# Moving three more second-convolution groups ahead of the B phase, with chunk 2 of the T tiles sharing a slot with chunk 1 instead of chunk 0

A Trainium2 kernel in raw Bass, reviewed for correctness before it was run.

## The reference

~~~python
import numpy as np
import jax
import jax.numpy as jnp
def _softmax(x, axis=-1):
    return jax.nn.softmax(x, axis=axis)
def _gelu(x):
    return jax.nn.gelu(x, approximate=True)
def _silu(x):
    return jax.nn.silu(x)
def _sigmoid(x):
    return jax.nn.sigmoid(x)
def _layernorm(x, axis=-1, eps=1e-5):
    m = jnp.mean(x, axis=axis, keepdims=True)
    v = jnp.var(x, axis=axis, keepdims=True)
    return (x - m) / jnp.sqrt(v + eps)
def _scatter_add(tgt, idx, src, axis=0):
    return tgt.at[idx].add(src)
def _segment_sum(src, seg, n):
    return jax.ops.segment_sum(src, seg, n)
kernel_name = 'mk_conv_preact_d2_conv_nchw512_6dc32e'
def setup_inputs(seed: int = 0):
    np.random.seed(seed)
    _w = jnp.asarray
    def _rec_inputs():
        import jax
        import jax.numpy as jnp
        _gk = jax.random.key(seed)
        x = -9.26e-05 + 0.9999 * jax.random.normal(jax.random.fold_in(_gk, 1), (32, 512, 48, 48), jnp.float32)
        return x
    x = _rec_inputs()
    def _L0_conv_setup():
        import jax, jax.numpy as jnp
        import numpy as np
        K = 3
        M = 4
        key = jax.random.key(seed)
        ks = jax.random.split(key, 10)
        N, C, H, W = (32, 512, 48, 48)
        Cm = C // M
        P = 512
        sc = 0.05
        x = jax.random.normal(ks[0], (N, C, H, W), jnp.float32)
        Wc = jax.random.normal(ks[1], (Cm, C), jnp.float32) * sc
        bc = jax.random.normal(ks[2], (Cm,), jnp.float32) * sc
        Wkk = jax.random.normal(ks[3], (K * K,), jnp.float32) * sc
        bkk = jax.random.normal(ks[4], (K * K,), jnp.float32) * sc
        Wck = jax.random.normal(ks[5], (Cm, 2), jnp.float32) * sc
        bck = jax.random.normal(ks[6], (Cm,), jnp.float32) * sc
        b_ad = jax.random.normal(ks[7], (Cm,), jnp.float32) * sc
        Wf = jax.random.normal(ks[8], (P, Cm), jnp.float32) * sc
        bf = jax.random.normal(ks[9], (P,), jnp.float32) * sc
        return {'x': x, 'Wc': Wc, 'bc': bc, 'Wkk': Wkk, 'bkk': bkk, 'Wck': Wck, 'bck': bck, 'b_ad': b_ad, 'Wf': Wf, 'bf': bf}
    _L0_conv_all = _L0_conv_setup()
    _L0_conv_in = {k: v for k, v in _L0_conv_all.items() if k in ('Wc', 'bc', 'Wkk', 'bkk', 'Wck', 'bck', 'b_ad', 'Wf', 'bf', )}
    del _L0_conv_all
    def _L1_conv_setup():
        import jax, jax.numpy as jnp
        import numpy as np
        key = jax.random.key(seed)
        k1, k2 = jax.random.split(key)
        B, Cin, Cout, K, H, W = (32, 16, 16, 3, 256, 256)
        x = jax.random.normal(k1, (1, B * Cin, H, W), dtype=jnp.float32)
        kernels = jax.random.normal(k2, (B * Cout, Cin, K, K), dtype=jnp.float32)
        return {'x': x, 'kernels': kernels, 'batch_size': B}
    _L1_conv_all = _L1_conv_setup()
    _L1_conv_in = {k: v for k, v in _L1_conv_all.items() if k in ('kernels', )}
    del _L1_conv_all
    return {
        "x": x,
        "L0_conv_Wc": _L0_conv_in["Wc"],
        "L0_conv_bc": _L0_conv_in["bc"],
        "L0_conv_Wkk": _L0_conv_in["Wkk"],
        "L0_conv_bkk": _L0_conv_in["bkk"],
        "L0_conv_Wck": _L0_conv_in["Wck"],
        "L0_conv_bck": _L0_conv_in["bck"],
        "L0_conv_b_ad": _L0_conv_in["b_ad"],
        "L0_conv_Wf": _L0_conv_in["Wf"],
        "L0_conv_bf": _L0_conv_in["bf"],
        "L1_conv_kernels": _L1_conv_in["kernels"],
    }
def reference(x, L0_conv_Wc, L0_conv_bc, L0_conv_Wkk, L0_conv_bkk, L0_conv_Wck, L0_conv_bck, L0_conv_b_ad, L0_conv_Wf, L0_conv_bf, L1_conv_kernels):
    import jax
    import jax.numpy as jnp
    def _L0_conv_ref(x, Wc, bc, Wkk, bkk, Wck, bck, b_ad, Wf, bf):
        import jax, jax.numpy as jnp
        import numpy as np
        K = 3
        M = 4
        N, C, H, W = x.shape
        Cm = Wc.shape[0]
        k = K
        pad = (k - 1) // 2
        f = jax.nn.relu(jnp.einsum('oc,nchw->nohw', Wc, x) + bc[None, :, None, None])
        gk1 = jax.nn.relu(jnp.mean(x, axis=(2, 3)) @ Wc.T + bc)
        g_kern = (gk1[:, :, None] * Wkk[None, None, :] + bkk[None, None, :]).reshape(N, Cm, k, k)
        xm = x.reshape(N, C, k, H // k, k, W // k).max(axis=(3, 5))
        sk = jax.nn.relu(jnp.einsum('oc,nckl->nokl', Wc, xm) + bc[None, :, None, None])
        gs = jnp.stack([g_kern, sk], axis=2)
        dynW = jax.nn.relu(jnp.einsum('oj,ncjkl->nockl', Wck, gs) + bck[None, :, None, None, None])
        def conv_one(fn, wn):
            return jax.lax.conv_general_dilated(fn[None], wn, window_strides=(1, 1), padding=[(pad, pad), (pad, pad)])[0]
        y = jax.vmap(conv_one)(f, dynW) + b_ad[None, :, None, None]
        out = jnp.einsum('oc,nchw->nohw', Wf, y) + bf[None, :, None, None]
        return out
    def _L1_conv_ref(x, kernels, batch_size):
        import jax, jax.numpy as jnp
        import numpy as np
        return jax.lax.conv_general_dilated(x, kernels, window_strides=(1, 1), padding='SAME', dimension_numbers=('NCHW', 'OIHW', 'NCHW'), feature_group_count=batch_size)
    def _gn(v, G=32, eps=1e-5):
        B_, C_, H_, W_ = v.shape
        g = v.reshape(B_, G, C_ // G, H_, W_)
        m = jnp.mean(g, axis=(2, 3, 4), keepdims=True)
        s = jnp.var(g, axis=(2, 3, 4), keepdims=True)
        return ((g - m) / jnp.sqrt(s + eps)).reshape(v.shape)
    def _ln_c(v, eps=1e-6):
        m = jnp.mean(v, axis=1, keepdims=True)
        s = jnp.var(v, axis=1, keepdims=True)
        return (v - m) / jnp.sqrt(s + eps)
    def _ln_t(v, eps=1e-5):
        m = jnp.mean(v, axis=-1, keepdims=True)
        s = jnp.var(v, axis=-1, keepdims=True)
        return (v - m) / jnp.sqrt(s + eps)
    def _to_tokens(v):
        B_, C_, H_, W_ = v.shape
        return v.reshape(B_, C_, H_ * W_).transpose(0, 2, 1)
    def _from_tokens(t, like):
        B_, C_, H_, W_ = like.shape
        return t.transpose(0, 2, 1).reshape(B_, C_, H_, W_)
    x = x + _L0_conv_ref(_gn(x), L0_conv_Wc, L0_conv_bc, L0_conv_Wkk, L0_conv_bkk, L0_conv_Wck, L0_conv_bck, L0_conv_b_ad, L0_conv_Wf, L0_conv_bf)
    x = x + _L1_conv_ref(_gn(x), L1_conv_kernels, 32)
    return x
_drawn_inputs = setup_inputs
def setup_inputs(seed=0):
    import zlib
    import numpy as np
    out = dict(_drawn_inputs(seed))
    spreads = {}
    factors = {'L0_conv_bc': 8.0,
     'L0_conv_Wkk': 64.0,
     'L0_conv_bkk': 27.782,
     'L0_conv_b_ad': 44.279,
     'L0_conv_bf': 24.515}
    for name, (base, spread) in spreads.items():
        noise = np.random.default_rng([zlib.crc32(name.encode()), seed]).standard_normal(out[name].shape)
        drawn = base * np.exp(spread * noise) if base else spread * noise
        out[name] = jnp.asarray(drawn.astype(out[name].dtype))
    for name, factor in factors.items():
        out[name] = (out[name] * factor).astype(out[name].dtype)
    return out
~~~

## The kernel before

This version passed the check below.

Parts that the change does not touch are left out, as marked.

~~~python
from contextlib import ExitStack
import concourse.bass as bass
from concourse import mybir
F32 = mybir.dt.float32
F32R = mybir.dt.float32r
F16 = mybir.dt.float16
ALU = mybir.AluOpType
ACT = mybir.ActivationFunctionType
AX = mybir.AxisListType
P = 128
N, C, H, W = 32, 512, 48, 48
Q = C // P
PX = H * W
CM = 128
TAPS = 9
GC = 16
GQ = P // GC
G = C // GC
OR_ = 6
IR = OR_ + 2
NB = H // OR_
M6 = OR_ * GC
BW = NB * W
ROW = 512
AT = 64
TILES = [(0, 10), (10, 10), (20, 10), (30, 10), (40, 8)]
NT = len(TILES)
X_TILES = ((0, 3), (3, NT))
MAXW = 480
UNITS = NT * Q
EPS = 1e-5
XSCALE = 256.0
WSCALE = 8192.0
XS_RING, HL_RING, U_RING = 5, 4, 2
C_BANKS = 3
C_AFTER = (2, 4, 6, 8)
D_FIRST = 13
EARLY = 3
LATE = {D_FIRST + 1: (0, 1), D_FIRST + 2: (2, 3)}
AT_X1_SUMS = D_FIRST + 2
AT_X1_MEANS = D_FIRST + 3
AT_SQUARES = (18, 20, 23, 26)
AT_X1_VARIANCES = 27
AT_SPREAD = AT_X1_VARIANCES + 1
AT_MEANS = D_FIRST + 4
AT_SUMS = (D_FIRST + 5, D_FIRST + 7)
AT_VARIANCES = D_FIRST + 6
AT_ROOT = D_FIRST + 9
AT_SCALED = D_FIRST + 9
AT_X_LOW = (28, 29, 30, 31)
AT_SCALES = 6
SQ_BLOCKS = ((0, 3), (3, 5), (5, 8))
SQUARES = Q * len(SQ_BLOCKS)
PREP_AT = (5, 6, 7, 8, 9, 11)
PREP_IN_B = (4, 2)
PREP_C = (0, 2, 3, 4, 3)
PREP_FIRST = (0, 0, 1, 2, 3)
DYN_LOW_AT = 10
STORE_AT = {20: 1, 28: 2}
TAIL_STORE_AT = {12: 0, 20: 1}
CELL = 16
BANDS = H // CELL
BAND = CELL * W
PIECES = Q * BANDS
assert 2 * PIECES == len(PREP_AT) + sum(PREP_IN_B) + sum(PREP_C) == Q * sum(PREP_FIRST)
STAGES = 4
HALF = BAND // 2
def row_parts(r0, rows):
    out, r = [], r0
    while r < r0 + rows:
        e = min(r0 + rows, (r // OR_ + 1) * OR_)
        out.append((r, e - r))
        r = e
    return out
PARTS = [row_parts(r0, rows) for r0, rows in TILES]
PART_SUM = [sum(len(p) for p in PARTS[:t]) for t in range(NT + 1)]
X1_OPS = Q * PART_SUM[NT]
def x1_count(t, c):
    return Q * PART_SUM[t] + (c + 1) * len(PARTS[t])
def partition_of(p):
    return GC * {0: 6, 7: 7}.get(p, p - 1)
CONSTS = 13
K_PARTS = 3
X1_DMAS = 16 * (Q + 2)
T_DMAS = 3
T_SLOT = [0, 1, 0, 2]
def build(nc, x, wct, bc, wkk, bkk, wck, bck, b_ad, wft, bf, kt, out):
    x_d = x.rearrange("n (q p) h w -> n q p (h w)", q=Q)
    scratch = nc.dram_tensor("x1_rows", (N, Q, OR_, P, ROW), F32, kind="Internal").ap()
    sc_w = scratch.rearrange("n q k p m -> n q p k m")
    sc_m = scratch.rearrange("n q k p m -> n k p q m")
    sc_k = scratch.rearrange("n q k (c j) m -> n q (k c) j m", j=GQ)
    with ExitStack() as ctx:
        def sb(name, shape, dt=F32):
            return ctx.enter_context(nc.sbuf_tensor(name, shape, dt))
        def bank(name):
            return ctx.enter_context(nc.psum_tensor(name, [P, 512], F32))
        def sem(name):
            return ctx.enter_context(nc.semaphore(name))
        xb = sb("xb", [P, Q, PX])
        x1b = sb("x1b", [P, Q, OR_, NB, W])
        mrow = sb("mrow", [P, Q, W])
        tb = sb("tb", [P, 3, GQ, NB, W])
        fh = sb("fh", [P, H + 2, W + 2], F32R)
        fl = sb("fl", [P, H + 2, W + 2], F32R)
        k_h = sb("k_h", [P, G, 3, M6], F16)
        k_l = sb("k_l", [P, G, 3, M6], F16)
        xs = sb("xs", [P, XS_RING, 2, MAXW], F32R)
        hl = sb("hl", [P, HL_RING, 2, NB, W + 2], F16)
        un = sb("un", [P, U_RING, NB, W])
        dynh = sb("dynh", [P, TAPS, CM], F32R)
        dynl = sb("dynl", [P, TAPS, CM], F32R)
        dtmp = sb("dtmp", [P, TAPS, CM])
        wc = sb("wc", [P, Q, CM])
        wch = sb("wch", [P, Q, CM], F32R)
        wcl = sb("wcl", [P, Q, CM], F32R)
        wfh = sb("wfh", [P, C], F32R)
        wfl = sb("wfl", [P, C], F32R)
        rows = sb("rows", [P, 3, CM])
        ind = sb("ind", [P, GC, GQ])
        ones = sb("ones", [P, P])
        bmat = sb("bmat", [P, CM], F32R)
        onesr = sb("onesr", [P, W], F32R)
        ind8 = sb("ind8", [P, GQ])
        bcc = sb("bcc", [P, 1])
        badc = sb("badc", [P, 1])
        bfc = sb("bfc", [P, Q])
        kk9 = sb("kk9", [P, 2, TAPS])
        eps = sb("eps", [P, 2])
        kout = sb("kout", [P, 4])
        bst = sb("bst", [P, Q, 2 * BANDS, 6])
        mv = sb("mv", [P, Q, 2])
        cent = sb("cent", [P, Q, TAPS + 1])
        mx = sb("mx", [P, Q, TAPS])
        negm = sb("negm", [P, Q])
        va = sb("va", [P, 6, Q])
        ggs = sb("ggs", [P, TAPS + 1])
        gk = sb("gk", [P, TAPS])
        sums = sb("sums", [P, Q, PART_SUM[NT]])
        nmean = sb("nmean", [P, Q])
        cen = sb("cen", [P, Q])
        m2 = sb("m2", [P, Q, len(SQ_BLOCKS)])
        vb = sb("vb", [P, 5, Q])
        spread = sb("spread", [P, 2, Q, GQ])
        vt = sb("vt", [P, 5, G])
        s_t = sb("s_t", [P, G])
        b_t = sb("b_t", [P, G])
        pac = [bank(f"pac{i}") for i in range(C_BANKS)]
        pb = [bank(f"pb{i}") for i in range(2)]
        pd = [bank(f"pd{i}") for i in range(2)]
        ps = bank("ps")
        const_in = sem("const_in")
        kt_in = sem("kt_in")
        x_first = [sem(f"x_first{c}") for c in range(Q)]
        x_in = [sem(f"x_in{i}") for i in range(2)]
        t_in = [sem(f"t_in{c}") for c in range(Q)]
        staged = [sem(f"staged{i}") for i in range(STAGES)]
        x1_out = sem("x1_out")
        stored = [sem(f"stored{c}") for c in range(Q)]
        pool_const = sem("pool_const")
        group_const = sem("group_const")
        bands_zero = sem("bands_zero")
        k_scaled = sem("k_scaled")
        k_hi = sem("k_hi")
        k_lo = sem("k_lo")
        kmax_all = sem("kmax_all")
        kmax_part = sem("kmax_part")
        vec_const = sem("vec_const")
        dve_const = sem("dve_const")
        dve_prep = sem("dve_prep")
        dve_dyn = sem("dve_dyn")
        dve_stat = sem("dve_stat")
        prep_done = sem("prep_done")
        stat_ready = sem("stat_ready")
        cent_done = sem("cent_done")
        dyn_sum = sem("dyn_sum")
        dyn_hi = sem("dyn_hi")
        stat_mm = sem("stat_mm")
        stat_mm2 = sem("stat_mm2")
        stat_ready2 = sem("stat_ready2")
        sd_done = sem("sd_done")
        sd2_done = sem("sd2_done")
        negm_done = sem("negm_done")
        wc_done = sem("wc_done")
        dyn_done = sem("dyn_done")
        st_done = sem("st_done")
        mrow_done = sem("mrow_done")
        nmean_done = sem("nmean_done")
        xs_hi = sem("xs_hi")
        xs_lo = sem("xs_lo")
        a_mm = sem("a_mm")
        f_hi = sem("f_hi")
        f_lo = sem("f_lo")
        b_mm = sem("b_mm")
        y_hi = sem("y_hi")
        y_lo = sem("y_lo")
        c_mm = sem("c_mm")
        x1_done = sem("x1_done")
        cen_done = sem("cen_done")
        sq_done = sem("sq_done")
        var_done = sem("var_done")
        u_done = sem("u_done")
        hl_hi = sem("hl_hi")
        hl_lo = sem("hl_lo")
        d_mm = sem("d_mm")
        out_done = sem("out_done")
        def f32(ap):
            return ap.bitcast(F32)
        wcs = dtmp[:, 0:Q, :]
        stage = tb[:, :, :, :, :].rearrange("p a j b w -> p (a j b w)").rearrange("p (g m) -> p g m", m=M6)
        stage_flat = tb[:, :, :, :, :].rearrange("p a j b w -> p (a j b w)")
        kh_flat = k_h[:, :, :, :].rearrange("p g t m -> p (g t m)")
        kl_flat = k_l[:, :, :, :].rearrange("p g t m -> p (g t m)")
        kt_once = un[:, :, :, :].rearrange("p a b w -> p (a b w)")[:, 0:kt.shape[0] * kt.shape[1] * kt.shape[2] // P]
        kt_flat = kt.rearrange("c g m -> (c g m)").rearrange("(p m) -> p m", p=P)
        def kernel_part(i):
            m = GQ * BW
            b = (2, 0, 1)[i]
            return stage_flat[:, b * m:(b + 1) * m], kh_flat[:, b * m:(b + 1) * m], kl_flat[:, b * m:(b + 1) * m]
        x_stage = stage_flat[:, 2 * GQ * BW:].rearrange("p (s m) -> p s m", s=STAGES)
        def t_slot(c):
            return tb[:, T_SLOT[c], :, :, :]
        def reached(eng, semaphore, value):
            if not isinstance(value, int) or value > 0:
                eng.wait_ge(semaphore, value)
        def images(eng, step, **first):
            step(0, d=False)
            step(1, **first)
            with nc.Fori(2, N - 1, engines=[eng.engine], hint_back_edge=True) as n:
                step(n)
            step(N - 1, more=False)
        block = ctx.enter_context(nc.Block())
        @block.sync
        def _(sp):
            def load_x(n, part):
                t0, t1 = X_TILES[part]
                sp.wait_ge(x1_done, (n - 1) * X1_OPS + Q * PART_SUM[t1])
                lo, hi = TILES[t0][0] * W, (TILES[t1 - 1][0] + TILES[t1 - 1][1]) * W
                for c in range(Q):
                    sp.dma_start(xb[:, c, lo:hi], x_d[n, c, :, lo:hi]).then_inc(x_in[part], 16)
            def stage_x(n, pieces):
                for i in pieces:
                    c, band = divmod(i, BANDS)
                    sp.wait_ge(prep_done, PIECES * n + i - STAGES + 1 if i >= STAGES else PIECES * n)
                    sp.dma_start(x_stage[:, i % STAGES, :], x_d[n, c, :, band * BAND:(band + 1) * BAND]).then_inc(staged[i % STAGES], 16)
            def write_x1(n):
                sp.wait_ge(x1_done, (n + 1) * X1_OPS)
                src = x1b[:, :, :, :, :].rearrange("p q k b w -> p q k (b w)")
                for c in range(Q):
                    sp.dma_start(sc_w[n, c, :, :, AT:AT + BW], src[:, c]).then_inc(x1_out, 16)
            def write_means(n):
                sp.wait_ge(mrow_done, n + 1)
                sp.dma_start(sc_m[n, 0, :, :, AT + BW:AT + BW + W], mrow[:, :, :]).then_inc(x1_out, 16)
                sp.dma_start(sc_m[n, OR_ - 1, :, :, AT - W:AT], mrow[:, :, :]).then_inc(x1_out, 16)
            def load_t(n, c):
                if c == 0:
                    sp.wait_ge(x1_out, (n + 1) * X1_DMAS)
                reached(sp, stored[{0: 2, 2: 0}.get(c, c)], (n + 1 if c == 2 else n) * 16)
                above, below = partition_of(0), partition_of(IR - 1)
                dst = t_slot(c).rearrange("p j b w -> p j (b w)")
                sp.dma_start(dst[0:M6], sc_k[n, c, :, :, AT:AT + BW]).then_inc(t_in[c], 16)
                sp.dma_start(dst[above:above + GC], sc_k[n, c, M6 - GC:M6, :, AT - W:AT - W + BW]).then_inc(t_in[c], 16)
                sp.dma_start(dst[below:below + GC], sc_k[n, c, 0:GC, :, AT + W:AT + W + BW]).then_inc(t_in[c], 16)
            def step(n, d=True, more=True):
                if more:
                    reached(sp, stored[3], (n - 1) * 16 if d else 0)
                    if not d:
                        sp.wait_ge(k_lo, 1)
                    stage_x(n + 1, range(STAGES + 2))
                if d:
                    load_t(n - 1, 2)
                if more:
                    stage_x(n + 1, range(STAGES + 2, PIECES))
                    load_x(n + 1, 0)
                    sp.wait_ge(prep_done, PIECES * (n + 2))
                if d:
                    load_t(n - 1, 3)
                write_x1(n)
                if more:
                    load_x(n + 1, 1)
                write_means(n)
                if not d:
                    sp.wait_ge(k_lo, K_PARTS)
                load_t(n, 0)
                load_t(n, 1)
            for c in range(Q):
                sp.dma_start(xb[:, c, :], x_d[0, c]).then_inc(x_first[c], 16)
            for dst, src in ((wc[:, :, :], wct), (dtmp[:, 0:4, :].rearrange("p a b -> p (a b)"), wft),
                             (rows[:, 0, :], wck[0].partition_broadcast(P)), (rows[:, 1, :], wck[1].partition_broadcast(P)),
                             (rows[:, 2, :], bck.partition_broadcast(P)), (kk9[:, 0, :], wkk.partition_broadcast(P)),
                             (kk9[:, 1, :], bkk.partition_broadcast(P)), (bcc[:, :], bc.rearrange("(p a) -> p a", a=1)),
                             (badc[:, :], b_ad.rearrange("(p a) -> p a", a=1)), (bfc[:, :], bf),
                             (dtmp[0:1, Q, :], bc.rearrange("(a p) -> a p", a=1)),
                             (dtmp[32:33, Q, :], bc.rearrange("(a p) -> a p", a=1)), (kt_once, kt_flat)):
                sp.dma_start(dst, src).then_inc(const_in, 16)
            sp.wait_ge(bands_zero, 1)
            for p in range(IR):
                lo, hi = max(0, p - 2), min(OR_ - 1, p)
                k, at = partition_of(p), 2 - p + lo
                sp.dma_start(stage[k:k + GC, :, lo * GC:(hi + 1) * GC],
                             kt[:, :, at * GC:(at + hi - lo + 1) * GC]).then_inc(kt_in, 16)
            images(sp, step)
            load_t(N - 1, 3)
            load_t(N - 1, 2)
            for c in range(Q):
                sp.wait_ge(stored[c], N * 16)
        @block.gpsimd
        def _(pool):
            pool.memset(stage, 0.0).then_inc(bands_zero, 1)
            pool.memset(ind[:, :, :], 1.0).then_inc(pool_const, 1)
            for n, sign in enumerate((1, -1)):
                pool.wait_ge(pool_const, n + 1)
                pool.affine_select(out=ind[:, :, :], in_=ind[:, :, :], compare_op=ALU.is_ge, fill=0.0, base=0,
                                   pattern=[[-sign * GQ, GC], [-sign, GQ]], channel_multiplier=sign).then_inc(pool_const, 1)
            pool.wait_ge(kmax_part, 1)
            pool.partition_all_reduce(kout[:, 1:2], kout[:, 0:1], P, bass.bass_isa.ReduceOp.max).then_inc(kmax_all, 1)
            for i in range(K_PARTS):
                pool.wait_ge(k_hi, i + 1)
                scaled, high, low = kernel_part(i)
                pool.tensor_tensor(low, scaled, high, ALU.subtract).then_inc(k_lo, 1)
            def d_groups(n, groups):
                for g in groups:
                    pool.wait_ge(hl_hi, n * G + g + 1)
                    pool.tensor_tensor(hl[:, g % HL_RING, 1, :, 1:W + 1], un[:, g % U_RING], hl[:, g % HL_RING, 0, :, 1:W + 1],
                                       ALU.subtract).then_inc(hl_lo, 1)
            def step(n, d=True, more=True):
                if d:
                    d_groups(n - 1, range(G))
            images(pool, step)
            d_groups(N - 1, range(G))
        @block.scalar
        def _(act):
            def d_groups(n, groups):
                for g in groups:
                    if g % GQ == 0:
                        act.wait_ge(t_in[g // GQ], (n + 1) * 16 * T_DMAS)
                    if g == 0:
                        act.wait_ge(st_done, n + 1)
                    reached(act, hl_lo, n * G + g - U_RING + 1)
                    act.activation(un[:, g % U_RING], t_slot(g // GQ)[:, g % GQ], ACT.Identity,
                                   bias=b_t[:, g:g + 1], scale=s_t[:, g:g + 1]).then_inc(u_done, 1)
                    act.wait_ge(u_done, n * G + g + 1)
                    reached(act, d_mm, n * G + g - HL_RING + 1)
                    act.activation(hl[:, g % HL_RING, 0, :, 1:W + 1], un[:, g % U_RING], ACT.Copy).then_inc(hl_hi, 1)
            def store(n, c):
                act.wait_ge(out_done, n * G + (c + 1) * GQ)
                act.dma_start(out[n, c], t_slot(c)[0:M6].rearrange("p j b w -> p (j b w)")).then_inc(stored[c], 16)
            def f_high(n, t):
                r0, nr = TILES[t]
                act.wait_ge(a_mm, n * UNITS + Q * (t + 1))
                if t == 0:
                    reached(act, b_mm, n * NT)
                act.activation(fh[:, r0 + 1:r0 + 1 + nr, 1:W + 1], pac[t % 2][:, 0:nr * W].rearrange("p (r w) -> p r w", w=W),
                               ACT.Relu).then_inc(f_hi, 1)
            def a_phase(n, d, last):
                for t, (r0, nr) in enumerate(TILES):
                    for c in range(Q):
                        i = t * Q + c
                        if i == 0:
                            act.wait_ge(negm_done, n + 1)
                            reached(act, sq_done, n * SQUARES)
                        if not d and t == 0:
                            act.wait_ge(x_first[c], 16)
                        for part, (t0, _) in enumerate(X_TILES):
                            if d and c == 0 and t == t0:
                                act.wait_ge(x_in[part], n * 16 * Q)
                        reached(act, a_mm, n * UNITS + i - XS_RING + 1)
                        act.activation(xs[:, i % XS_RING, 0, 0:nr * W], xb[:, c, r0 * W:(r0 + nr) * W], ACT.Identity,
                                       bias=negm[:, c:c + 1]).then_inc(xs_hi, 1)
                    if t:
                        f_high(n, t - 1)
                    if last and d and t == 0:
                        store(n - 2, Q - 1)
                    if d and t == 1:
                        root_second(n - 1)
                if d:
                    d_groups(n - 1, range(EARLY))
                f_high(n, NT - 1)
            def y_high(n, t):
                nr = TILES[t][1]
                act.wait_ge(b_mm, n * NT + t + 1)
                reached(act, c_mm, n * UNITS + Q * (t - 1) if t >= 2 else n * UNITS)
                act.activation(xs[:, t % 2, 0, 0:nr * W], pb[t % 2][:, 0:nr * W], ACT.Identity,
                               bias=badc[:, 0:1]).then_inc(y_hi, 1)
            def center(n):
                act.wait_ge(x1_done, n * X1_OPS + Q * PART_SUM[1])
                reached(act, var_done, n)
                act.activation(cen[:, :], sums[:, :, 0], ACT.Copy, scale=-1.0 / (OR_ * W)).then_inc(cen_done, 1)
            def square(n, i):
                part, c = divmod(i, Q)
                lo, hi = SQ_BLOCKS[part]
                if i == 0:
                    act.wait_ge(cen_done, n + 1)
                last = (hi * OR_ - 1) // TILES[0][1]
                act.wait_ge(x1_done, n * X1_OPS + x1_count(last, c))
                reached(act, sq_done, n * SQUARES + i)
                m = (hi - lo) * W
                act.activation(xs[:, 2:XS_RING].rearrange("p a b m -> p (a b m)")[:, 0:OR_ * m].rearrange("p (k m) -> p k m", k=OR_),
                               x1b[:, c, :, lo:hi, :].rearrange("p k b w -> p k (b w)"), ACT.Square, bias=cen[:, c:c + 1],
                               accum_out=m2[:, c, part:part + 1]).then_inc(sq_done, 1)
            def root_first(n):
                act.wait_ge(stat_mm, 3 * n + 2)
                act.activation(va[:, 3, :], ps[:, 8:8 + Q], ACT.Sqrt, bias=eps[:, 0:1]).then_inc(sd_done, 1)
            def root_second(n):
                act.wait_ge(stat_mm2, 2 * n + 2)
                act.activation(vt[:, 0, :], ps[:, 96:96 + G], ACT.Sqrt, bias=eps[:, 1:2],
                               scale=XSCALE ** -2).then_inc(sd2_done, 1)
            def kernels(i):
                if i == 0:
                    act.wait_ge(kt_in, IR * 16)
                    act.wait_ge(vec_const, 2)
                scaled, high, _ = kernel_part(i)
                act.activation(scaled, scaled, ACT.Copy, scale=kout[:, 0:1]).then_inc(k_scaled, 1)
                act.wait_ge(k_scaled, i + 1)
                act.activation(high, scaled, ACT.Copy).then_inc(k_hi, 1)
            def step(n, d=True, more=True, last=True):
                a_phase(n, d, last)
                if d:
                    d_groups(n - 1, range(EARLY, D_FIRST))
                    store(n - 1, 0)
                act.wait_ge(dyn_sum, 2 * (n + 1))
                act.activation(dynh[:, :, :], dtmp[:, :, :], ACT.Relu).then_inc(dyn_hi, 1)
                for t in range(NT - 1):
                    if not d and t < K_PARTS:
                        kernels(t)
                    y_high(n, t)
                    if t == 1:
                        center(n)
                    for c in range(Q) if t >= 2 else ():
                        square(n, (t - 2) * Q + c)
                if d:
                    d_groups(n - 1, range(D_FIRST, D_FIRST + EARLY))
                y_high(n, NT - 1)
                if d:
                    for g in range(D_FIRST + EARLY, G):
                        d_groups(n - 1, [g])
                        if g in STORE_AT:
                            store(n - 1, STORE_AT[g])
                        if g == AT_ROOT and more:
                            root_first(n + 1)
                        if g in AT_SQUARES:
                            square(n, 2 * Q + AT_SQUARES.index(g))
                else:
                    root_first(n + 1)
                    for c in range(Q):
                        square(n, 2 * Q + c)
            act.wait_ge(vec_const, 1)
            root_first(0)
            images(act, step, last=False)
            root_second(N - 1)
            store(N - 2, Q - 1)
            for g in range(G):
                d_groups(N - 1, [g])
                if g in TAIL_STORE_AT:
                    store(N - 1, TAIL_STORE_AT[g])
            store(N - 1, 2)
            store(N - 1, 3)
        @block.vector
        def _(vec):
            def chain(semaphore, n, per_image):
                count = [0]
                def go(ins):
                    count[0] += 1
                    assert count[0] <= per_image
                    ins.then_inc(semaphore, 1)
                    vec.wait_ge(semaphore, n * per_image + count[0])
                return go
            go_const = chain(dve_const, 0, 5)
            def memsets():
                vec.memset(f32(fh[:, :, :]), 0.0)
                vec.memset(f32(fl[:, :, :]), 0.0)
                vec.memset(hl[:, :, :, :, :], 0.0)
                vec.memset(f32(onesr[:, :]), 1.0)
                vec.memset(ones[:, :], 1.0 / GC)
                vec.memset(f32(bmat[:, :]), 0.0)
                vec.memset(eps[:, 0:1], EPS)
                vec.memset(eps[:, 1:2], EPS / XSCALE ** 2).then_inc(vec_const, 1)
            def groups():
                vec.wait_ge(pool_const, 3)
                vec.tensor_reduce(ind8[:, :], ind[:, :, :].rearrange("p c j -> p j c"), AX.X, ALU.add).then_inc(group_const, 1)
                vec.wait_ge(group_const, 1)
                vec.tensor_scalar(ind[:, :, :], ind8[:, :].unsqueeze(1).to_broadcast([P, GC, GQ]), 1.0 / GC, None,
                                  ALU.mult).then_inc(group_const, 1)
            def kernel_maximum():
                vec.wait_ge(const_in, CONSTS * 16)
                vec.tensor_reduce(kout[:, 0:1], kt_once, AX.X, ALU.max, apply_absolute_value=True).then_inc(kmax_part, 1)
            def constants():
                vec.wait_ge(vec_const, 1)
                wf32 = dtmp[:, 0:4, :].rearrange("p a b -> p (a b)")
                vec.tensor_copy(bmat[0:1, :], dtmp[0:1, Q, :])
                vec.tensor_copy(bmat[32:33, :], dtmp[32:33, Q, :])
                go_const(vec.tensor_copy(wfh[:, :], wf32))
                vec.tensor_tensor(wfl[:, :], wf32, f32(wfh[:, :]), ALU.subtract)
                go_const(vec.tensor_tensor(dtmp[32:33, Q + 1, :], dtmp[32:33, Q, :], f32(bmat[32:33, :]), ALU.subtract))
                go_const(vec.tensor_copy(bmat[32:33, :], dtmp[32:33, Q + 1, :]))
                vec.wait_ge(kmax_all, 1)
                go_const(vec.tensor_scalar(kout[:, 3:4], kout[:, 1:2], 1e-30, 1.0 / WSCALE, ALU.max, ALU.mult))
                go_const(vec.reciprocal(kout[:, 0:1], kout[:, 3:4]))
                vec.tensor_scalar(kout[:, 2:3], kout[:, 3:4], 1.0 / XSCALE, None, ALU.mult).then_inc(vec_const, 1)
            def inverse_root(out_, sd, half_v, go):
                go(vec.reciprocal(out_, sd))
                go(vec.tensor_tensor(sd, out_, out_, ALU.mult))
                go(vec.tensor_tensor(sd, sd, half_v, ALU.mult))
                return vec.scalar_tensor_tensor(out=out_, in0=sd, scalar=1.5, in1=out_, op0=ALU.add, op1=ALU.mult)
            def prep_half(n, h, first=False):
                i, part = divmod(h, 2)
                c, band = divmod(i, BANDS)
                if first:
                    vec.wait_ge(x_first[c], 16)
                    src = xb[:, c, band * BAND:(band + 1) * BAND]
                else:
                    vec.wait_ge(staged[i % STAGES], ((n - 1) * BANDS + i // STAGES + 1) * 16)
                    src = x_stage[:, i % STAGES, :]
                for half in range(2) if part == 0 else ():
                    vec.bn_stats(bst[:, c, 2 * band + half, :], src[:, half * HALF:(half + 1) * HALF])
                if part == 1:
                    vec.tensor_reduce(mx[:, c, 3 * band:3 * band + 3], src.rearrange("p (r l w) -> p l r w", r=CELL, l=3),
                                      AX.XY, ALU.max).then_inc(prep_done, 1)
            PREP_LINKS = 8
            def prep_means(n):
                vec.wait_ge(prep_done, PIECES * (n + 1))
                vec.tensor_copy(cent[:, :, 0:TAPS], mx[:, :, :])
                for c in range(Q):
                    ins = vec.bn_aggr(mv[:, c, :], bst[:, c].rearrange("p t s -> p (t s)"))
                ins.then_inc(stat_ready, 1)
            def prep_variances(n):
                vec.wait_ge(stat_mm, 3 * n + 1)
                vec.tensor_scalar(negm[:, :], ps[:, 0:Q], -1.0, None, ALU.mult).then_inc(negm_done, 1)
                vec.wait_ge(negm_done, n + 1)
                vec.tensor_tensor(va[:, 0, :], mv[:, :, 0], negm[:, :], ALU.add).then_inc(dve_prep, 1)
                vec.wait_ge(dve_prep, PREP_LINKS * n + 1)
                vec.tensor_tensor(va[:, 1, :], va[:, 0, :], va[:, 0, :], ALU.mult).then_inc(dve_prep, 1)
                vec.wait_ge(dve_prep, PREP_LINKS * n + 2)
# ... lines 534 to 537 left out
            def prep_scaled(n, step):
# ... lines 539 to 548 left out
                elif step == 1:
# ... lines 550 to 552 left out
                    ins.then_inc(stat_ready, 1)
                else:
                    vec.wait_ge(stat_ready, 3 * (n + 1))
                    vec.tensor_copy(wch[:, :, :], wcs[:, :, :]).then_inc(dve_prep, 1)
                    vec.wait_ge(dve_prep, PREP_LINKS * (n + 1))
                    vec.tensor_tensor(wcl[:, :, :], wcs[:, :, :], f32(wch[:, :, :]), ALU.subtract).then_inc(wc_done, 1)
            DYN_LINKS = 4
            DYN_HALVES = (range(5, TAPS), range(5))
# ... lines 561 to 581 left out
            STAT_LINKS = 12
# ... lines 583 to 587 left out
            def x1_group_means(n):
                vec.wait_ge(stat_mm2, 2 * n + 1)
                reached(vec, x1_out, n * X1_DMAS)
                vec.tensor_scalar(mrow[:, :, :], ps[:, 32:32 + Q].unsqueeze(2).to_broadcast([P, Q, W]), -1.0, None,
                                  ALU.mult).then_inc(mrow_done, 1)
# ... lines 593 to 611 left out
            SCALE_STEPS = 6
            def x1_scales(n, step):
# ... lines 614 to 619 left out
                elif step == 1:
                    reached(vec, u_done, n * G)
                    vec.reciprocal(s_t[:, :], vt[:, 0, :]).then_inc(dve_stat, 1)
                elif step == 2:
# ... lines 624 to 626 left out
                elif step == 4:
                    vec.scalar_tensor_tensor(out=s_t[:, :], in0=vt[:, 0, :], scalar=1.5, in1=s_t[:, :], op0=ALU.add,
                                             op1=ALU.mult).then_inc(dve_stat, 1)
                else:
                    vec.tensor_tensor(b_t[:, :], ps[:, 64:64 + G], s_t[:, :], ALU.mult).then_inc(st_done, 1)
            def x_low(n, i):
# ... lines 633 to 651 left out
            def residual(n, t, c):
                if t == 0 and c == 0:
                    reached(vec, x1_out, n * X1_DMAS)
                vec.wait_ge(c_mm, n * UNITS + t * Q + c + 1)
                acc = pac[(t * Q + c) % C_BANKS]
# ... lines 657 to 671 left out
            def step(n, d=True, more=True):
# ... lines 673 to 689 left out
                h = 0
                for g in range(D_FIRST) if d else ():
                    output(n - 1, g)
                    if dyn_steps:
                        dyn_steps.pop(0)(n, DYN_HALVES[g % 2])
                    if g == DYN_LOW_AT:
                        dyn_low(n)
                    if more and g in PREP_AT:
                        prep_half(n + 1, h)
                        h += 1
                for _ in range(PREP_IN_B[0] if d and more else 0):
                    prep_half(n + 1, h)
                    h += 1
                y_low(n, 0)
                for _ in range(PREP_IN_B[1] if d and more else 0):
                    prep_half(n + 1, h)
                    h += 1
                for t in range(1, NT):
                    for c in range(Q):
                        if c == Q - 1:
                            y_low(n, t)
                        residual(n, t - 1, c)
                        for _ in range(PREP_FIRST[t] if not d else more and c < PREP_C[t]):
                            prep_half(n + 1, h)
                            h += 1
                for g in range(D_FIRST, G):
                    for c in LATE.get(g, ()):
                        residual(n, NT - 1, c)
                    if d:
# ... lines 719 to 721 left out
                    if g == AT_X1_MEANS:
                        x1_group_means(n)
                    if g == AT_X1_VARIANCES:
                        x1_variances(n)
                    if more:
# ... lines 727 to 750 left out
        def _(pe):
# ... lines 752 to 777 left out
            def b_tile(n, t):
                r0, nr = TILES[t]
                pe.wait_ge(f_lo, n * NT + min(t + 2, NT))
                reached(pe, y_lo, n * NT + t - 1 if t >= 2 else n * NT)
                acc = pb[t % 2][:, 0:nr * W].rearrange("p (r w) -> p r w", w=W)
                for k in range(TAPS):
# ... lines 784 to 790 left out
            def d_group(n, g):
                pe.wait_ge(hl_lo, n * G + g + 1)
                reached(pe, out_done, n * G + g - 1)
                acc = pd[g % 2][0:M6, 0:BW].rearrange("p (b w) -> p b w", w=W)
                s = g % HL_RING
# ... lines 796 to 818 left out
            def step(n, d=True, more=True):
                pe.wait_ge(wc_done, n + 1)
                reached(pe, x1_done, n * X1_OPS)
                for t in range(NT):
                    a_tile(n, t)
                kernel_inputs(n)
                if d:
                    for g in range(D_FIRST):
                        d_group(n - 1, g)
                pe.wait_ge(dyn_done, n + 1)
                for t in range(NT):
                    b_tile(n, t)
                for g in range(D_FIRST, G):
                    for c in LATE.get(g, ()):
                        c_unit(n, NT - 1, c)
                    if d:
# ... lines 835 to 853 left out
INPUTS = ["x", "wct", "bc", "wkk", "bkk", "wck", "bck", "b_ad", "wft", "bf", "kt"]
def kernel(x, L0_conv_Wc, L0_conv_bc, L0_conv_Wkk, L0_conv_bkk, L0_conv_Wck, L0_conv_bck, L0_conv_b_ad, L0_conv_Wf,
# ... lines 856 to 874 left out
    for name in INPUTS:
        a = np.ascontiguousarray(laid_out[name])
        arrays[name] = a
        aps[name] = nc.dram_tensor(name, a.shape, mybir.dt.from_np(a.dtype), kind="ExternalInput").ap()
    out = nc.dram_tensor("out", (N, Q, M6, GQ * BW), F32, kind="ExternalOutput").ap()
# ... lines 880 to 884 left out
~~~

## The change

The change raises `D_FIRST` from 13 to 16, so that all groups of chunks 0 and 1 of the previous image run before the dynamic convolution of the current one. Both chunks can then be stored early. Chunk 2 now takes chunk 1's slot of `tb`, which leaves chunk 0's slot free for the next image as soon as chunk 0 is stored. The preparation halves, the last squares and the variance step move later to fit the new split.

~~~diff
--- before.py
+++ after.py
@@ -33,15 +33,15 @@
 WSCALE = 8192.0
 XS_RING, HL_RING, U_RING = 5, 4, 2
 C_BANKS = 3
 C_AFTER = (2, 4, 6, 8)
-D_FIRST = 13
+D_FIRST = 16
 EARLY = 3
 LATE = {D_FIRST + 1: (0, 1), D_FIRST + 2: (2, 3)}
 AT_X1_SUMS = D_FIRST + 2
 AT_X1_MEANS = D_FIRST + 3
-AT_SQUARES = (18, 20, 23, 26)
-AT_X1_VARIANCES = 27
+AT_SQUARES = (20, 22, 25, 27)
+AT_X1_VARIANCES = 28
 AT_SPREAD = AT_X1_VARIANCES + 1
 AT_MEANS = D_FIRST + 4
 AT_SUMS = (D_FIRST + 5, D_FIRST + 7)
 AT_VARIANCES = D_FIRST + 6
@@ -50,14 +50,14 @@
 AT_X_LOW = (28, 29, 30, 31)
 AT_SCALES = 6
 SQ_BLOCKS = ((0, 3), (3, 5), (5, 8))
 SQUARES = Q * len(SQ_BLOCKS)
-PREP_AT = (5, 6, 7, 8, 9, 11)
+PREP_AT = (5, 6, 8, 9, 11, 13)
 PREP_IN_B = (4, 2)
 PREP_C = (0, 2, 3, 4, 3)
 PREP_FIRST = (0, 0, 1, 2, 3)
 DYN_LOW_AT = 10
-STORE_AT = {20: 1, 28: 2}
+STORE_AT = {28: 2}
 TAIL_STORE_AT = {12: 0, 20: 1}
 CELL = 16
 BANDS = H // CELL
 BAND = CELL * W
@@ -82,9 +82,9 @@
 CONSTS = 13
 K_PARTS = 3
 X1_DMAS = 16 * (Q + 2)
 T_DMAS = 3
-T_SLOT = [0, 1, 0, 2]
+T_SLOT = [0, 1, 1, 2]
 def build(nc, x, wct, bc, wkk, bkk, wck, bck, b_ad, wft, bf, kt, out):
     x_d = x.rearrange("n (q p) h w -> n q p (h w)", q=Q)
     scratch = nc.dram_tensor("x1_rows", (N, Q, OR_, P, ROW), F32, kind="Internal").ap()
     sc_w = scratch.rearrange("n q k p m -> n q p k m")
@@ -254,9 +254,9 @@
                 sp.dma_start(sc_m[n, OR_ - 1, :, :, AT - W:AT], mrow[:, :, :]).then_inc(x1_out, 16)
             def load_t(n, c):
                 if c == 0:
                     sp.wait_ge(x1_out, (n + 1) * X1_DMAS)
-                reached(sp, stored[{0: 2, 2: 0}.get(c, c)], (n + 1 if c == 2 else n) * 16)
+                reached(sp, stored[{1: 2, 2: 1}.get(c, c)], (n + 1 if c == 2 else n) * 16)
                 above, below = partition_of(0), partition_of(IR - 1)
                 dst = t_slot(c).rearrange("p j b w -> p j (b w)")
                 sp.dma_start(dst[0:M6], sc_k[n, c, :, :, AT:AT + BW]).then_inc(t_in[c], 16)
                 sp.dma_start(dst[above:above + GC], sc_k[n, c, M6 - GC:M6, :, AT - W:AT - W + BW]).then_inc(t_in[c], 16)
@@ -415,12 +415,15 @@
                 act.activation(high, scaled, ACT.Copy).then_inc(k_hi, 1)
             def step(n, d=True, more=True, last=True):
                 a_phase(n, d, last)
                 if d:
-                    d_groups(n - 1, range(EARLY, D_FIRST))
+                    d_groups(n - 1, range(EARLY, D_FIRST - 3))
                     store(n - 1, 0)
+                    d_groups(n - 1, range(D_FIRST - 3, D_FIRST))
                 act.wait_ge(dyn_sum, 2 * (n + 1))
                 act.activation(dynh[:, :, :], dtmp[:, :, :], ACT.Relu).then_inc(dyn_hi, 1)
+                if d:
+                    store(n - 1, 1)
                 for t in range(NT - 1):
                     if not d and t < K_PARTS:
                         kernels(t)
                     y_high(n, t)
~~~

## The check

The check is the build for the chip, then a run in the instruction-level simulator with its race detector on. The run must end, and the outputs must be finite and agree with the reference within bounds. The ways it can end:

A. it passes
B. a data race: two accesses to the same memory (SBUF, PSUM or DRAM) that nothing orders, a PSUM bank conflict among them
C. a semaphore race: a wait that different increments can meet, or an increment or clear that is not ordered with a wait and can change what the wait sees
D. deadlock or hang: instructions wait on each other for ever, whether the build finds the cycle, the simulator stops, or the run times out
E. NaN or inf turns up in an output or on the way
F. wrong values: finite, but they differ from the reference by more than the check allows
G. a read of memory that was never written or still holds another tile's data, or an access out of bounds
H. the build refuses the kernel: no space, an operand or instruction that the hardware rules do not allow, or a check of the builder such as low-precision accumulation
I. the chip stops the program with an error

## The review, before the run

**Slots and their waits.** `T_SLOT = [0, 1, 1, 2]` gives slot 1 this order: load c1, store c1, load c2, store c2, then load c1 of the next image. With `{1: 2, 2: 1}`, `load_t(n, 2)` waits for `stored[1] >= (n+1)*16` and `load_t(n, 1)` waits for `stored[2] >= n*16`. `load_t(n, 0)` waits for its own chunk's store of the image before. `store` waits for `out_done`, which follows the group's matmul and its `un` read. No load overwrites live bytes, so no data race appears here. Slot 2 and `x_stage` keep their old order.

**Steady state, step n.**
- ACT runs groups 3..12, `store(n-1, 0)`, groups 13..15, the `dynh` Relu, then `store(n-1, 1)`, which needs `out_done >= (n-1)*32+16`. VectorE produces outputs 0..15 in `range(D_FIRST)`, so this wait is met.
- Presumably `dyn_low` at g=10 waits for the Relu, so ACT must first finish group 15. That needs 12 groups of image n-1 in `d_mm`. PE's group 11 needs 10 in `out_done`, and 11 are done by then.
- SP stages pieces 0..5, then waits for `stored[1]`. VectorE uses pieces 0..2 in the first loop and 3..5 around `y_low(n, 0)`. Piece 6 is first needed at t=1, after the store can go.
- ACT's group 16 comes after `store(n-1, 1)`, so chunk 2 can load.

**Schedule constants.** The halves still add up: 6 + 6 + 12 = 24. ACT's late loop starts at 19, and 20, 22, 25, 27 and 28 all lie inside it. The last square at 27 precedes `x1_variances` at 28. The prep chain (20, 21, 22, 23, 25) keeps its spacing, and three `prep_scaled` steps from 25 fit before 32 if they run one per group. On VectorE, `x_low(n+1, 0)` at 28 follows `x1_variances`. It needs only `xs_hi`, and ACT can reach that with outputs through 28 done.

**PSUM.** `pd` still alternates by `g % 2` under `out_done`. The `ps` writes and reads keep their relative order: sums, root, spread. Numerics do not change.

**Tail, the place that deserves the least trust.** The last image has no following `step`. The stores of its chunks 0 and 1 come from ACT's tail loop and `TAIL_STORE_AT = {12: 0, 20: 1}`, which the change leaves alone. With N = 32:
- SP ends with `load_t(N - 1, 3)` and `load_t(N - 1, 2)`. The latter now waits for `stored[1] >= 32*16 = 512`.
- The in-step `store(n - 1, 1)` covers images 0..30 only, which gives 496. The last 16 come from `store(31, 1)` in the tail.
- The tail issues `store(31, 1)` only at g=20, after `d_groups(N - 1, [20])`.
- At g=16, `if g % GQ == 0` makes ACT wait for `t_in[2] >= 32*16*3 = 1536`. The last 48 come from `load_t(31, 2)`.

SP therefore waits for a store that ACT issues after group 20, while ACT waits at group 16 for the load SP has not issued. No other code increments either semaphore. Before the change, chunk 2 waited for `stored[0]`, which the tail stored at g=12, ahead of group 16. The tail needs chunk 1's store after group 15 and before group 16. GpSimd, PE and VectorE then stall behind ACT.

All earlier images can finish, so the stop comes at the end of the run, unless the hidden lines hold an earlier fault. The visible constants give no sign of one.

Chances: A 2, B 2, C 1, D 92, E 0, F 1, G 1, H 1, I 0.

Forecast: D.

## The result

The version deadlocked.

~~~text
DeadlockException: Deadlock detected!
simulate(): machine quiescent with 29 timeline(s) still parked — deadlock:
  core 0 I-2111: parked on SemWait { wait: SyncWait { sync_type: semaphore, id: 110, ant_name: Some("t_in2"), wait_mode: sem_ge_imm, wait_value: Some(1536), wait_reg: None }, receive_overhead_ns: 4 }
  core 0 I-3813: parked on SemWait { wait: SyncWait { sync_type: semaphore, id: 166, ant_name: Some("d_mm"), wait_mode: sem_ge_imm, wait_value: Some(1009), wait_reg: None }, receive_overhead_ns: 7 }
  core 0 I-3815: parked on DeviceAcquire { device: Engine { engine: DVE, component: WAIT_STAGE }, role: OTHER, parts: DeviceParts { mask: 65535, mode: 0 } }
  core 0 I-3817: parked on DeviceAcquire { device: Engine { engine: DVE, component: WAIT_STAGE }, role: OTHER, parts: DeviceParts { mask: 65535, mode: 0 } }
  core 0 I-3819: parked on DeviceAcquire { device: Engine { engine: DVE, component: WAIT_STAGE }, role: OTHER, parts: DeviceParts { mask: 65535, mode: 0 } }
  core 0 I-3821: parked on DeviceAcquire { device: Engine { engine: DVE, component: WAIT_STAGE }, role: OTHER, parts: DeviceParts { mask: 65535, mode: 0 } }
  core 0 I-3823: parked on DeviceAcquire { device: Engine { engine: DVE, component: WAIT_STAGE }, role: OTHER, parts: DeviceParts { mask: 65535, mode: 0 } }
  core 0 I-3825: parked on DeviceAcquire { device: Engine { engine: DVE, component: WAIT_STAGE }, role: OTHER, parts: DeviceParts { mask: 65535, mode: 0 } }
  core 0 I-3827: parked on DeviceAcquire { device: Engine { engine: DVE, component: WAIT_STAGE }, role: OTHER, parts: DeviceParts { mask: 65535, mode: 0 } }
  core 0 I-3829: parked on DeviceAcquire { device: Engine { engine: DVE, component: WAIT_STAGE }, role: OTHER, parts: DeviceParts { mask: 65535, mode: 0 } }
  core 0 I-3837: parked on DeviceAcquire { device: Engine { engine: DVE, component: ISSUE_QUEUE }, role: OTHER, parts: DeviceParts { mask: 65535, mode: 0 } }
  core 0 I-456: parked on SemWait { wait: SyncWait { sync_type: semaphore, id: 118, ant_name: Some("stored1"), wait_mode: sem_ge_imm, wait_value: Some(512), wait_reg: None }, receive_overhead_ns: 0 }
  core 0 I-6585: parked on SemWait { wait: SyncWait { sync_type: semaphore, id: 165, ant_name: Some("hl_lo"), wait_mode: sem_ge_imm, wait_value: Some(1009), wait_reg: None }, receive_overhead_ns: 12 }
  core 0 I-780: parked on SemWait { wait: SyncWait { sync_type: semaphore, id: 164, ant_name: Some("hl_hi"), wait_mode: sem_ge_imm, wait_value: Some(1009), wait_reg: None }, receive_overhead_ns: 35 }
~~~

## The repair

A later version passed the same check. Against the failing version:

~~~diff
--- before.py
+++ after.py
@@ -51,19 +51,19 @@
 AT_SCALES = 6
 SQ_BLOCKS = ((0, 3), (3, 5), (5, 8))
 SQUARES = Q * len(SQ_BLOCKS)
 PREP_AT = (5, 6, 8, 9, 11, 13)
 PREP_IN_B = (4, 2)
 PREP_C = (0, 2, 3, 4, 3)
 PREP_FIRST = (0, 0, 1, 2, 3)
 DYN_LOW_AT = 10
 STORE_AT = {28: 2}
-TAIL_STORE_AT = {12: 0, 20: 1}
+TAIL_STORE_AT = {12: 0, 15: 1}
 CELL = 16
 BANDS = H // CELL
 BAND = CELL * W
 PIECES = Q * BANDS
 assert 2 * PIECES == len(PREP_AT) + sum(PREP_IN_B) + sum(PREP_C) == Q * sum(PREP_FIRST)
 STAGES = 4
 HALF = BAND // 2
 def row_parts(r0, rows):
     out, r = [], r0
~~~

## Why

The fault lies in the tail for the last image. It comes from the new slot dependency meeting a store position that the change left alone.

**The lines.** `T_SLOT = [0, 1, 1, 2]` puts chunk 2 of the T tiles where chunk 1 was. Accordingly, `load_t(n, 2)` now waits on `stored[{1: 2, 2: 1}.get(c, c)]`, which is `stored[1]`, for `(n + 1) * 16`. For images 0 to 30 the added `store(n - 1, 1)` in ACT's `step` stands before group 16, so the load is released in time. Image 31 has no following step. Its chunk 1 store comes from the tail, where `TAIL_STORE_AT = {12: 0, 20: 1}` still places it after group 20.

**The order in each stream.**
- On SP, after `images(sp, step)`, the code runs `load_t(N - 1, 3)` and then `load_t(N - 1, 2)`. In the latter the wait `stored[1] >= 32*16 = 512` stands ahead of the three `dma_start` calls that raise `t_in[2]`.
- On ACT, the tail loop reaches `g = 16`. There `if g % GQ == 0` (with `GQ = 8`) waits for `t_in[2] >= 32*16*3 = 1536`. The call `store(31, 1)` stands later, after `g = 20`.

The in-step stores bring `stored[1]` to 31*16 = 496. The last 16 can come only from `store(31, 1)`. So ACT waits for SP's load of chunk 2, and SP waits for a store that ACT has yet to reach.

**The message.** It shows `t_in2` waited on for 1536 and `stored1` for 512. SP's final loop also waits for `stored[1]` at `N * 16`, but `load_t(31, 2)` meets the same value first, so SP cannot have gone past it. The other three named waits all have value 1009 = 31*32 + 16 + 1, which is group 16 of image 31:
- `hl_hi` for GpSimd, behind ACT;
- `hl_lo` for PE, behind GpSimd;
- `d_mm` for VectorE, behind PE.

The DVE entries on the wait stage and issue queue are VectorE instructions queued behind that wait. The message lists 14 of the 29 parked timelines.

**Why the earlier version passed.** Chunk 2 then shared slot 0 and waited for `stored[0]`, which the tail raised after `g = 12`, ahead of group 16. Storing chunk 1 at `g = 20` did no harm, because nothing reused slot 1 within the same image.

**The repair.** Its single changed line is `TAIL_STORE_AT = {12: 0, 15: 1}`. ACT now issues `store(31, 1)` after group 15. That store waits for `out_done >= 31*32 + 16 = 1008`, which depends only on groups 0 to 15, all already issued by ACT. `stored[1]` then reaches 512, SP loads chunk 2, and group 16 can start. This removes the cycle; it does not merely quiet the check.

Position 15 is the only one in that loop that works. Later positions fall after the wait at group 16. At 14 or earlier, ACT would wait for the output of group 15 before doing its own part of that group (not run).

The entry `12: 0` is unchanged and is not part of the cycle. The values of `D_FIRST`, `PREP_AT`, `AT_SQUARES` and `AT_X1_VARIANCES` stay as they were in the failing version, and the repaired version passes, so they are no cause by themselves. Neither run shows whether the new schedule is faster.

## On a chip

The same hang would occur on a chip. Both waits are plain semaphore waits in the emitted streams, and in the printed code only `load_t` raises `t_in[2]` and only `store` raises `stored[1]`; the Trainium skill page "Debugging Trainium Hangs" gives an unsatisfiable set of semaphore waits as a cause of a kernel hang, which the runtime reports once its execution timeout runs out. This was not run on a chip.

## The review in hindsight

The review named the cause and the letter. The deciding step was to treat the last image apart from the loop: "The last image has no following `step`." It then followed the new `stored[1]` wait to each place that raises that semaphore. It counted 31 in-step stores as 496 against the needed 512, and found the missing 16 at `g = 20`, behind ACT's own wait at `g = 16`.

Both wait values it gave for the cycle, 512 and 1536, appear in the tool's message. It also said that GpSimd, PE and VectorE would stall behind ACT, and the three waits at 1009 show this. The placement it asked for, "after group 15 and before group 16", is the repair.

Its check of the steady state was sound as well. The 1009 values show that all earlier images got through, and the repaired version passed with that schedule unchanged.

## What to carry to other kernels

When a change alters which buffers share a slot, list every place that issues the store which frees the slot: first image, loop body, last step and tail. In each of them, check that the issuing engine's stream has this store before its own wait for the next load into that slot, and after its own part of the work that the store waits for. Count the semaphore for the last trip separately, because a position that was free under the old sharing can close a cycle under the new one.
